# A change to a kernel

A Trainium2 kernel in raw Bass. Each change is traced through the code before it is run; then its result is given, and at the end why.

## The inputs

The reference program's inputs, by name, type and shape:

~~~text
x: float32 [128, 64, 768]
adj: bool [128, 64, 64]
L0_gnn_Wq: float32 [768, 768]
L0_gnn_bq: float32 [768]
L0_gnn_Wk: float32 [768, 768]
L0_gnn_bk: float32 [768]
L0_gnn_Wv: float32 [768, 768]
L0_gnn_bv: float32 [768]
L0_gnn_Wf: float32 [768, 768]
L0_gnn_bf: float32 [768]
L1_gnn_W: float32 [12, 768, 64]
L1_gnn_b: float32 [64]
L1_gnn_w_src: float32 [12, 64, 1]
L1_gnn_w_dst: float32 [12, 64, 1]
L1_gnn_H_w: float32 [768, 768]
L1_gnn_H_b: float32 [768]
~~~

## The kernel

This version passes the check below. Parts that the changes do not touch are left out, as marked.

~~~python
from contextlib import ExitStack
import concourse.bass as bass
import numpy as np
from concourse import mybir
F32 = mybir.dt.float32
F16 = mybir.dt.float16
BF16 = mybir.dt.bfloat16
U32 = mybir.dt.uint32
U8 = mybir.dt.uint8
ALU = mybir.AluOpType
ACT = mybir.ActivationFunctionType
AX_X = mybir.AxisListType.X
AX_XY = mybir.AxisListType.XY
MAX_OVER_PARTITIONS = bass.bass_isa.ReduceOp.max
P = 128
T = 2
# ... lines 17 to 19 left out
ALPHA = 0.2
# ... lines 21 to 26 left out
P_TOP = 2.0 ** 14
EXPONENT = 0x7F800000
TINY = 2.0 ** -100
WQ, WK, WV, WF, WL, WG = range(6)
# ... lines 31 to 46 left out
def build_two_layer_gnn(nc, x, adj, wq, bq, wk, bk, wv, bv, wf, bf, wl, b1, w_src, w_dst, wg, bg, out):
    G, N, C = x.shape
    KT = C // P
    H0, H1 = C // 128, w_src.shape[0]
    E1 = C // H1
    PARTS1 = 3 * H1
# ... lines 53 to 58 left out
    with ExitStack() as ctx:
        def sb(name, shape, dt=F32):
            return ctx.enter_context(nc.sbuf_tensor(name, shape, dt))
        def sem(name):
            return ctx.enter_context(nc.semaphore(name))
        pair_att = [ctx.enter_context(nc.psum_tensor(f"pair_att{t}", [P, 1024], F32)) for t in range(2)]
        pair_prj = [ctx.enter_context(nc.psum_tensor(f"pair_prj{t}", [P, 1024], F32)) for t in range(2)]
# ... lines 66 to 73 left out
        b1_row = sb("b1_row", [P, E1])
        bq_col = sb("bq_col", [P, KT])
        bk_col = sb("bk_col", [P, KT])
        ident = sb("ident", [P, P])
        ident_bf = sb("ident_bf", [P, P], BF16)
        in_graph = sb("in_graph", [P, 2])
        node_eye = sb("node_eye", [P, N], BF16)
        of_head = sb("of_head", [P, H1])
        of_graph = sb("of_graph", [P, 2])
        logit_lhs = sb("logit_lhs", [P, T, P], BF16)
        dst_terms = sb("dst_terms", [P, T, P], BF16)
        PAST_PARTS = T * 2 * PARTS1
        parts_place = sb("parts_place", [P, PAST_PARTS + P - 2 * PARTS1], BF16)
        parts = parts_place[:, 0:PAST_PARTS].rearrange("p (t s q) -> p t s q", t=T, s=2)
        rest = sb("rest", [P, T, 2, H1])
        neg_l1 = sb("neg_l1", [P, 1])
# ... lines 90 to 102 left out
        not_adj = sb("not_adj", [P, T, N], U8)
# ... lines 104 to 114 left out
        src_dst = sb("src_dst", [P, T, 2, H1])
# ... lines 116 to 126 left out
        h1v_hi, h1v_lo = split(0, "p (t c) -> p t c", t=T)
# ... lines 128 to 131 left out
        rows = tiles(13)
# ... lines 133 to 141 left out
        p1 = p1_place[:].rearrange("p (t a n) -> p t a n", t=T, a=H1)
# ... lines 143 to 148 left out
        pt1 = [halves(arena, 7 * C, a=H1), halves(p1_place, 0, a=H1)]
# ... lines 150 to 157 left out
        def gaps_in(flat):
            return flat.rearrange("p (s u n) -> p s u n", s=2, u=GAPS + H1)[:, :, 0:GAPS + H1:2, :]
        def gaps(first):
            return gaps_in(arena[:, first:first + SPREAD].bitcast(F16))
        h_lo = rows.rearrange("p t c -> p (t c)").bitcast(F16).rearrange("p (t s c) -> p t s c", t=T, s=2)[:, :, 0, :]
        h_hi_full = h_hi[:].rearrange("p t c -> p (t c)").bitcast(F32)
        bv_row = h_hi_full
        bv_hi, bv_lo = [p0_place[:].bitcast(F16)[:, n * C:(n + 1) * C].rearrange("p (k n) -> p k n", k=KT)
                        for n in range(2)]
        late_hi, late_lo = [w[:, WL:WG + 1].rearrange("p m k n -> p (m k n)").bitcast(F32) for w in (w_hi, w_lo)]
        spent = [w[:, WQ:WF + 1].rearrange("p m k n -> p (m k n)").bitcast(F32) for w in (w_hi, w_lo)]
        end_flat = w_lo[:, WQ].rearrange("p k n -> p (k n)")[:, 0:2 * SPREAD]
# ... lines 170 to 175 stand in the diff
            return [spent[n][:, u * C:(u + 1) * C] for u in range(first, first + 3)]
        def scratch(t, g):
            if is_end(g):
                return end_units(0, 3 * t) if g == GROUPS - 2 else end_units(1, 6 + 3 * t)
            return s1, s2, s3
# ... lines 181 to 195 left out
        logit_rhs = [s.bitcast(BF16)[:, 0:C] for s in (s2, s3)]
# ... lines 197 to 224 left out
        not_adj_made = sem("not_adj_made")
# ... lines 226 to 248 left out
        end_turned = sem("end_turned")
        end_hi = sem("end_hi")
        end_lo = sem("end_lo")
# ... lines 252 to 285 left out
        h_psum = sem("h_psum")
        h_hi_ready = sem("h_hi_ready")
        th_ready = sem("th_ready")
        h_ready = sem("h_ready")
        src_prod = sem("src_prod")
        dst_prod = sem("dst_prod")
        src_ready = sem("src_ready")
        dst_ready = sem("dst_ready")
        part1_ready = sem("part1_ready")
        rest_ready = sem("rest_ready")
        part2_ready = sem("part2_ready")
        parts_ready = sem("parts_ready")
        dst_terms_ready = sem("dst_terms_ready")
        lhs_psum = sem("lhs_psum")
        rhs_psum = sem("rhs_psum")
        logit_lhs_ready = sem("logit_lhs_ready")
        logit_rhs_ready = sem("logit_rhs_ready")
        g_psum = sem("g_psum")
        g_ready = sem("g_ready")
        gate_ready = sem("gate_ready")
        z_psum = sem("z_psum")
        z_ready = sem("z_ready")
        leaky_ready = sem("leaky_ready")
        masked1 = sem("masked1")
        max1_ready = sem("max1_ready")
        shifted1 = sem("shifted1")
        exp1_ready = sem("exp1_ready")
# ... lines 313 to 315 left out
        o_psum = sem("o_psum")
        o_norm = sem("o_norm")
        o_biased = sem("o_biased")
# ... lines 319 to 343 left out
        def _(sp):
# ... lines 345 to 378 left out
            def transpose_blocks(pt, e, landed):
                for g in range(2):
                    r = slice(N * g, N * g + N)
                    sp.dma_start_transpose(pt[:, :, r], e[r, (1 - g) * N:(1 - g) * N + 2 * C]).then_inc(landed, DMA)
            def one(i, now, mid, last, nxt):
                j, p = i - 1, i - 2
                first = isinstance(i, int) and i == 0
                tail, final = mid and not now, last and not mid
                def first_probabilities(g, zeroed):
                    after_held(sp, transposes_held, p1_gaps, zeroed)
                    after_held(sp, transposes_held, p1_hi_made, 2 * g + 1)
                    transpose_blocks(pt1[0][0], e1[0], pt1_hi_landed[0])
                    after_held(sp, transposes_held, p1_lo_made, 2 * g + 1)
                    transpose_blocks(pt1[0][1], e1[1], pt1_lo_landed[0])
                def second_probabilities():
                    sp.wait_ge(p1_hi_made, 2 * p + 2)
                    transpose_blocks(end_pt1[0], end_e1[0], pt1_hi_landed[1])
                    sp.wait_ge(p1_lo_made, 2 * p + 2)
                    transpose_blocks(end_pt1[1], end_e1[1], pt1_lo_landed[1])
                def store(g, t):
                    after_alone(sp, eye_made, y_ready, 2 * g + t + 1)
                    sp.dma_start(out_g[g, :, t, :], held(g)[:, t, :]).then_inc(out_stored, DMA)
# ... lines 401 to 410 stand in the diff
                    return
                second = isinstance(i, int) and i == 1
                def load_adjacency():
                    after_alone(sp, eye_made, not_adj_made, i)
# ... lines 415 to 417 left out
                if last:
                    after_held(sp, transposes_held, p1_hi_made, 2 * p + 2)
                    after_held(sp, transposes_held, sum1_ready, 2 * p + 1)
                    transpose_blocks(pt1[1][0], e1[0], pt1_hi_landed[1])
# ... lines 422 to 435 left out
                if nxt and not first:
                    after_alone(sp, eye_made, ht_landed[1], LANDED * (j + 1))
                    sp.dma_start(rows, x_g[i + 1]).then_inc(rows_loaded, DMA)
# ... lines 439 to 455 left out
                if mid:
                    first_probabilities(j, j + 1)
            steps(sp, one)
            sp.wait_ge(out_stored, 2 * DMA * GROUPS)
        @block.tensor
# ... lines 461 to 473 stand in the diff
                for c in range(3):
                    o = (3 * half + c) * P
                    if not whole:
                        pe.wait_ge(wq_ready, 3 * half + c + 1)
                    for k in range(KT):
                        for n, (a, b) in enumerate(((0, 0), (0, 1), (1, 0))):
                            mm = nc.tensor.matmul(pair[:, c * 256:(c + 1) * 256], weight(m, k, a)[:, o:o + P],
                                                  (ht0_hi, ht0_lo)[b][:, k, :],
                                                  start=(k == 0 and n == 0), stop=(k == KT - 1 and n == 2))
                mm.then_inc(done, 1)
            def transpose_rows(t, done):
                for k in range(KT):
                    mm = nc.tensor.transpose(pair_prj[t][:, k * P:(k + 1) * P], rows[:, t, k * P:(k + 1) * P], ident[:])
                mm.then_inc(done, 1)
            def attend1(t, g):
                for a in range(H1):
                    c = slice(a * E1, (a + 1) * E1)
                    pt1_hi, pt1_lo = pt1_of(t, g)
                    parts = ((pt1_hi, h1v_hi), (pt1_hi, h1v_lo), (pt1_lo, h1v_hi))
                    for n, (pt, hv) in enumerate(parts):
                        mm = nc.tensor.matmul(pair_att[t][:, c], pt[:, a, :], hv[:, t, c], start=(n == 0), stop=(n == 2))
                mm.then_inc(o_psum, 1)
            def bias_of_values():
# ... lines 497 to 499 left out
                for lo, hi in ((0, 512), (512, C)):
                    for k in range(KT):
                        for n, (a, b) in enumerate(((0, 0), (0, 1), (1, 0))):
                            mm = nc.tensor.matmul(pair_prj[1][:, lo:hi], (bv_hi, bv_lo)[a][:, k, :],
                                                  weight(WF, k, b)[:, lo:hi],
                                                  start=(k == 0 and n == 0), stop=(k == KT - 1 and n == 2))
                mm.then_inc(bv_psum, 1)
# ... lines 507 to 511 left out
            nc.tensor.matmul(pair_att[0][0:2, 0:P], w_top[:, WQ, :], ident[:], start=True, stop=True)\
# ... lines 513 to 515 left out
            nc.tensor.matmul(pair_att[0][:, 512:513], ones[0:2, :], wq_rows[0:2, :], start=True, stop=True)\
                .then_inc(wq_spread, 1)
            def one(i, now, mid, last, nxt):
                j, p = i - 1, i - 2
                first = isinstance(i, int) and i == 0
                first_mid = isinstance(i, int) and i == 1
# ... lines 522 to 533 stand in the diff
                        pe.wait_ge(ht_landed[1], LANDED * (j + 1))
# ... lines 535 to 541 stand in the diff
                    pe.wait_ge(k_ready, 2 * i + t + 1)
                    project_rows(WV, lambda a, k: (ht0_hi, ht0_lo)[a][:, k, t * P:(t + 1) * P], t,
                                 pair_prj[t], v_psum)
                def attend(t):
                    if t == 0:
                        pe.wait_ge(h_ready, 2 * p + 2)
# ... lines 548 to 550 left out
                def scores():
                    pe.wait_ge(k_ready, 2 * i + 2)
                    for t in range(T):
                        if last:
                            pe.wait_ge(o_norm, 2 * p + t + 1)
                        else:
                            after(pe, ct_ready, 2 * i - 1 + t)
                        for h in range(H0):
                            for g in range(2):
                                nodes = slice(t * P + g * N, t * P + (g + 1) * N)
                                mm = nc.tensor.matmul(pair_att[t][g * N:(g + 1) * N, h * N:(h + 1) * N],
                                                      qt[:, h, nodes], kt[:, h, nodes], start=True, stop=True)
                        mm.then_inc(s_psum, 1)
                def context(t):
# ... lines 565 to 568 left out
                    for h in range(H0):
                        for n, (v, pt) in enumerate(parts0):
                            for g in range(2):
                                r = slice(g * N, (g + 1) * N)
                                mm = nc.tensor.matmul(pair_att[t][:, 512 * g + h * N:512 * g + (h + 1) * N],
                                                      v[r, t, h * P:(h + 1) * P], pt[r, t * H0 + h, r],
                                                      start=(n == 0), stop=(n == 2))
                    mm.then_inc(ct_psum, 1)
                def project_gate(t, between=None):
                    if first_mid:
# ... lines 579 to 585 stand in the diff
                    pe.wait_ge(dst_terms_ready, j + 1)
                    pe.wait_ge(g_ready, 2 * j + 1)
                    for t in range(T):
                        mm = nc.tensor.matmul(pair_prj[0][:, 512 + t * N:512 + (t + 1) * N],
                                              dst_terms[:, t, :], node_eye[:], start=True, stop=True)
                    mm.then_inc(rhs_psum, 1)
                    for t in range(T):
                        mm = nc.tensor.matmul(pair_prj[0][:, t * P:(t + 1) * P],
                                              parts_place[:, t * 2 * PARTS1:t * 2 * PARTS1 + P], ident_bf[:],
                                              start=True, stop=True)
                    mm.then_inc(lhs_psum, 1)
                def logits():
                    for t in range(T):
                        pe.wait_ge(logit_lhs_ready, j + 1)
                        pe.wait_ge(logit_rhs_ready, 2 * j + t + 1)
                        if now:
                            pe.wait_ge(ct_ready, 2 * i + t + 1)
                        else:
                            pe.wait_ge(o_norm, 2 * p + t + 1)
                        for lo, hi in ((0, 512), (512, C)):
# ... lines 606 to 611 stand in the diff
                        pe.wait_ge(bf_folded, 1)
                    if mid and t == 0:
                        pe.wait_ge(logit_lhs_ready, j + 1)
                        pe.wait_ge(logit_rhs_ready, 2 * j + 2)
                    elif mid:
                        pe.wait_ge(g_ready, 2 * j + 2)
                    else:
                        pe.wait_ge(v_ready, 2 * i + t + 1)
# ... lines 620 to 636 stand in the diff
                        pe.wait_ge(ht_first, 2)
                    else:
                        pe.wait_ge(ht_landed[0], LANDED * i)
                    after(pe, x1_ready, 2 * i - 1)
                    project_columns(WQ, 0, pair_prj[0], q_psum, whole=not first)
                    after(pe, x1_ready, 2 * i)
                    project_columns(WQ, 1, pair_prj[1], q_psum, whole=not first)
# ... lines 644 to 684 left out
        def _(dve):
            made = [0]
            def scale(ins):
# ... lines 688 to 766 left out
            def biased_columns(half, pair, dst, bias, m, ready):
                nc.vector.scalar_tensor_tensor(
                    dst[:, 3 * half:3 * half + 3, :], pair[:, 0:C].rearrange("p (c n) -> p c n", c=3), col(w_undo, m),
                    bias[:, 3 * half:3 * half + 3].unsqueeze(2).broadcast_to([P, 3, 2 * P]),
                    ALU.mult, ALU.add).then_inc(ready, 1)
            def p1_low(t, g):
                dve.wait_ge(p1_hi_made, 2 * g + t + 1)
                if t == 0:
                    after(dve, p1_gaps, min(g + 1, GROUPS - 1) if isinstance(g, int) else g + 1)
                elif not is_end(g):
                    dve.wait_ge(pt1_lo_landed[0], GRAPHS * (g + 1))
                elif g == GROUPS - 1:
                    dve.wait_ge(pt1_lo_landed[1], GRAPHS * g)
                e_hi, e_lo = e1_of(t, g)
                nc.vector.scalar_tensor_tensor(blocks(e_lo), p1[:, t], P_TOP, blocks(e_hi), ALU.mult, ALU.subtract)\
                    .then_inc(p1_lo_made, 1)
            def sum_and_invert(t, g):
                n = 2 * g + t + 1
                dve.wait_ge(exp1_ready, n)
                nc.vector.tensor_reduce(sum1[:, t, :], p1[:, t], AX_X, ALU.add).then_inc(sum1_ready, 1)
                dve.wait_ge(sum1_ready, n)
                nc.vector.reciprocal(rinv1[:, t, :], sum1[:, t, :]).then_inc(rinv1_ready, 1)
                dve.wait_ge(rinv1_ready, n)
                nc.vector.tensor_scalar(rinv1[:, t, :], rinv1[:, t, :], col(w_undo, 7), None, ALU.mult)\
                    .then_inc(rinv1_scaled, 1)
            def heads1(ap):
                return ap.rearrange("p (a n) -> p a n", a=H1)
            def output_first(t, p):
                s1, s2, s3 = scratch(t, p)
                dve.wait_ge(rinv1_scaled, 2 * p + t + 1)
                dve.wait_ge(o_psum, 2 * p + t + 1)
# ... lines 798 to 803 stand in the diff
                nc.vector.tensor_scalar(s2, s1, 0.0, None, ALU.min).then_inc(o_min, 1)
            def output_elu(t, p):
                s1, s2, s3 = scratch(t, p)
                n = 2 * p + t + 1
                dve.wait_ge(o_exp, n)
                nc.vector.scalar_tensor_tensor(s1, s2, -1.0, s1, ALU.add, ALU.max).then_inc(elu_ready, 1)
                dve.wait_ge(elu_ready, n)
                dve.wait_ge(h_again, n)
                nc.vector.tensor_tensor(s2, s1, s3, ALU.subtract).then_inc(diff_ready, 1)
            def output_gated(t, p):
                s1, s2, s3 = scratch(t, p)
                n = 2 * p + t + 1
                dve.wait_ge(diff_ready, n)
                dve.wait_ge(gate_ready, n)
                nc.vector.scalar_tensor_tensor(s2, gate_of(p)[:, t, :], 1.0, s2, ALU.add, ALU.mult).then_inc(gated, 1)
                dve.wait_ge(gated, n)
                dve.wait_ge(h_added, n)
                nc.vector.scalar_tensor_tensor(held(p)[:, t, :], s2, 0.5, held(p)[:, t, :], ALU.mult, ALU.add)\
                    .then_inc(y_ready, 1)
            def output_last(t, p):
                output_elu(t, p)
                output_gated(t, p)
            dve.wait_ge(eye_made, 1)
            nc.vector.tensor_copy(ident_bf[:], ident[:]).then_inc(rows_marked, 1)
            nc.vector.tensor_reduce(of_head[:], ident[:, 0:3 * PARTS1].rearrange("p (q a) -> p a q", a=H1), AX_X,
                                    ALU.add).then_inc(rows_marked, 1)
            nc.vector.tensor_reduce(of_graph[:], ident[:, PARTS1:3 * PARTS1].rearrange("p (g q) -> p g q", g=2), AX_X,
                                    ALU.add).then_inc(rows_marked, 1)
# ... lines 832 to 857 left out
            def one(i, now, mid, last, nxt):
                j, p = i - 1, i - 2
                first = isinstance(i, int) and i == 0
                tail, final = mid and not now, last and not mid
# ... lines 862 to 916 left out
                def context_low(t):
                    dve.wait_ge(ct_hi_ready, 2 * i + t + 1)
                    for g in range(2):
                        lo = nc.vector.scalar_tensor_tensor(ct_lo[:, t, :, g * N:(g + 1) * N], context_of(t, g), 1.0 / P_TOP,
                                                            ct_hi[:, t, :, g * N:(g + 1) * N], ALU.mult, ALU.subtract)
                    lo.then_inc(ct_ready, 1)
                def keep_x1(t):
                    dve.wait_ge(bf_added, 2 * i + t + 1)
                    dve.wait_ge(f_psum, 2 * i + t + 1)
                    nc.vector.scalar_tensor_tensor(x1[:, t, :], pair_prj[t][:, 0:C], col(w_undo, WF), x1[:, t, :],
                                                   ALU.mult, ALU.add).then_inc(x1_ready, 1)
                def gate_argument(t):
                    dve.wait_ge(g_psum, 2 * j + t + 1)
                    nc.vector.scalar_tensor_tensor(gate_of(j)[:, t, :], pair_prj[t][:, 0:C], col(w_undo, WG),
                                                   bg_row[:], ALU.mult, ALU.add).then_inc(g_ready, 1)
                def split_source_and_target():
                    whole = src_dst[:].rearrange("p t s a -> p (t s) a")
                    left = rest[:].rearrange("p t s a -> p (t s) a")
                    part = parts.rearrange("p t s (k a) -> p (t s) k a", k=3)
                    dve.wait_ge(src_ready, 2 * j + 2)
                    dve.wait_ge(dst_ready, 2 * j + 2)
                    nc.vector.tensor_copy(part[:, :, 0, :], whole).then_inc(part1_ready, 1)
                    dve.wait_ge(part1_ready, j + 1)
                    nc.vector.tensor_tensor(left, whole, part[:, :, 0, :], ALU.subtract).then_inc(rest_ready, 1)
                    dve.wait_ge(rest_ready, j + 1)
                    nc.vector.tensor_copy(part[:, :, 1, :], left).then_inc(part2_ready, 1)
                    dve.wait_ge(part2_ready, j + 1)
                    nc.vector.tensor_tensor(part[:, :, 2, :], left, part[:, :, 1, :], ALU.subtract)\
                        .then_inc(parts_ready, 1)
                def spread_over_heads(t):
                    dve.wait_ge(rhs_psum, j + 1)
                    nc.vector.tensor_tensor(
                        logit_rhs[t].rearrange("p (a n) -> p a n", a=H1),
                        pair_prj[0][:, 512 + t * N:512 + (t + 1) * N].unsqueeze(1).broadcast_to([P, H1, N]),
                        of_head[:].unsqueeze(2).broadcast_to([P, H1, N]), ALU.mult)\
                        .then_inc(logit_rhs_ready, 1)
                def leak_and_mask(t):
                    n = 2 * j + t + 1
                    dve.wait_ge(z_ready, n)
                    nc.vector.scalar_tensor_tensor(p1[:, t], p1[:, t], ALPHA, p1[:, t], ALU.mult, ALU.max)\
                        .then_inc(leaky_ready, 1)
# ... lines 958 to 963 stand in the diff
                    nc.vector.tensor_reduce(max1[:, t, :], p1[:, t], AX_X, ALU.max).then_inc(max1_ready, 1)
                    dve.wait_ge(max1_ready, n)
                    nc.vector.tensor_tensor(p1[:, t], p1[:, t], max1[:, t, :].unsqueeze(2).broadcast_to([P, H1, N]),
                                            ALU.subtract).then_inc(shifted1, 1)
                def fold_bias():
                    dve.wait_ge(bf_loaded, DMA)
                    dve.wait_ge(bv_psum, 1)
                    nc.vector.scalar_tensor_tensor(bf_row[:], pair_prj[1][:, 0:C], col(w_undo, 6), bf_row[:],
                                                   ALU.mult, ALU.add).then_inc(bf_folded, 1)
                if first:
# ... lines 974 to 1010 left out
                    nc.vector.tensor_scalar(not_adj[:], adj_u8[:], -1.0, 1.0, ALU.mult, ALU.add)\
                        .then_inc(not_adj_made, 1)
                    scale_weight(WG)
                    return
                def end_variance(t):
# ... lines 1016 to 1023 left out
                    nc.vector.tensor_scalar(var_eps[1][:, t:t + 1], mean_var[1][:, t, 1:2], EPS, 1.0 / (HN * HN),
                                            ALU.add, ALU.mult).then_inc(end_var, 1)
                def end_offset(t):
                    dve.wait_ge(end_rstd, t + 1)
                    nc.vector.scalar_tensor_tensor(shift[1][:, t:t + 1], mean_var[1][:, t, 0:1], -1.0,
                                                   rstd[1][:, t:t + 1], ALU.mult, ALU.mult).then_inc(end_shift, 1)
# ... lines 1030 to 1079 stand in the diff
                    dve.wait_ge(x1_ready, 2 * j + 2)
                    variance(1, x1, j)
                    offset(1, j)
                if last:
                    p1_low(1, p)
                if now:
                    dve.wait_ge(q_psum, 2 * i + 1)
                    biased_columns(0, pair_prj[0], qt, bq_col, WQ, q_ready)
# ... lines 1088 to 1189 left out
        def _(act):
# ... lines 1191 to 1194 left out
            def high_weight(m, half):
                act.wait_ge(weight_scaled, m + 1)
                nc.scalar.activation(w_hi[:, m, :, columns(half)], staging[m][:, :, columns(half)], ACT.Copy,
                                     scale=w_scale[:, m:m + 1]).then_inc(weight_hi, 1)
            def relu_of_normal(dst, n, src, t):
                return nc.scalar.activation(dst[:, t, :], src[:, t, :], ACT.Relu, bias=shift[n][:, t:t + 1],
                                            scale=rstd[n][:, t:t + 1])
# ... lines 1202 to 1206 left out
            def p1_high(t, g):
                act.wait_ge(exp1_ready, 2 * g + t + 1)
                if t == 1 and not is_end(g):
                    act.wait_ge(p1_lo_made, 2 * g + 1)
                    act.wait_ge(pt1_hi_landed[0], GRAPHS * (g + 1))
                elif t == 1:
                    act.wait_ge(end_gaps, 1)
                    if g == GROUPS - 1:
                        act.wait_ge(p1_lo_made, 2 * g)
                        act.wait_ge(pt1_hi_landed[1], GRAPHS * g)
                nc.scalar.activation(blocks(e1_of(t, g)[0]), p1[:, t], ACT.Copy, scale=P_TOP).then_inc(p1_hi_made, 1)
            def exponentials1(t, g):
                act.wait_ge(shifted1, 2 * g + t + 1)
                nc.scalar.activation(p1[:, t], p1[:, t], ACT.Exp).then_inc(exp1_ready, 1)
            def h_from_kept(t, p):
# ... lines 1222 to 1224 left out
                nc.scalar.activation(scratch(t, p)[2], held(p)[:, t, :], ACT.Relu, bias=keep_shift[:, t:t + 1],
                                     scale=keep_rstd[:, t:t + 1]).then_inc(h_again, 1)
# ... lines 1227 to 1235 left out
            for t in range(T):
                relu_of_normal(rows, 0, rows, t).then_inc(rows_first, 1)
# ... lines 1238 to 1243 left out
            for c in range(KT):
                nc.scalar.activation(w_hi[:, WQ, :, chunk(c)], staging[WQ][:, :, chunk(c)], ACT.Copy,
                                     scale=w_scale[:, WQ:WQ + 1]).then_inc(wq_hi, 1)
# ... lines 1247 to 1256 left out
            def one(i, now, mid, last, nxt):
                j, p = i - 1, i - 2
                first = isinstance(i, int) and i == 0
                tail, final = mid and not now, last and not mid
                def high_values(t):
# ... lines 1262 to 1268 stand in the diff
                    elif t == 0:
                        after(act, diff_ready, 2 * p + 2)
                    else:
# ... lines 1272 to 1281 stand in the diff
                        hi = nc.scalar.activation(ct_hi[:, t, :, g * N:(g + 1) * N], context_of(t, g), ACT.Copy,
                                                  scale=1.0 / P_TOP)
                    hi.then_inc(ct_hi_ready, 1)
                def gate_tanh(t):
                    act.wait_ge(g_ready, 2 * j + t + 1)
                    nc.scalar.activation(gate_of(j)[:, t, :], gate_of(j)[:, t, :], ACT.Tanh, scale=0.5)\
                        .then_inc(gate_ready, 1)
                def logit_left():
# ... lines 1290 to 1295 stand in the diff
                        .then_inc(z_ready, 1)
# ... lines 1297 to 1303 stand in the diff
                    relu_of_normal(rows, 1, x1, t).then_inc(end_full, 1)
                if tail:
# ... lines 1306 to 1328 stand in the diff
                    output_exp(0, p)
                    output_exp(1, p)
                    return
                if last:
                    p1_high(1, p)
# ... lines 1334 to 1349 left out
                if now:
                    act.wait_ge(s_psum, 2 * i + 2)
                    nc.scalar.activation(gaps(19 * C), zero[:].unsqueeze(2).unsqueeze(3).broadcast_to([P, 2, GAPS, N]),
                                         ACT.Copy).then_inc(p0_gaps, 1)
# ... lines 1354 to 1398 left out
        def _(pool):
# ... lines 1400 to 1430 left out
            def one(i, now, mid, last, nxt):
                j, p = i - 1, i - 2
                first = isinstance(i, int) and i == 0
                tail, final = mid and not now, last and not mid
                def add_bias(t):
                    pool.wait_ge(o_norm, 2 * p + t + 1)
                    o = scratch(t, p)[0].rearrange("p (a n) -> p a n", a=H1)
                    nc.gpsimd.tensor_tensor(o, o, b1_row[:].unsqueeze(1).broadcast_to([P, H1, E1]), ALU.add)\
                        .then_inc(o_biased, 1)
                def add_h(t, g):
                    pool.wait_ge(h_again, 2 * g + t + 1)
                    nc.gpsimd.tensor_tensor(held(g)[:, t, :], held(g)[:, t, :], scratch(t, g)[2], ALU.add)\
                        .then_inc(h_added, 1)
# ... lines 1444 to 1447 left out
                def keep_scales():
                    pool.wait_ge(h_again, 2 * p + 2)
                    pool.wait_ge(end_shift, 2)
                    both = to_true[:].broadcast_to([P, T])
                    nc.gpsimd.tensor_tensor(keep_rstd[:], rstd[1][:], both, ALU.mult)
                    nc.gpsimd.tensor_tensor(keep_shift[:], shift[1][:], both, ALU.mult).then_inc(kept, 1)
# ... lines 1454 to 1460 left out
                def products(t):
# ... lines 1462 to 1465 left out
                    elif not tail:
                        pool.wait_ge(dst_ready, 2 * j + 1)
                    nc.gpsimd.tensor_tensor(by_src, th, src_row[:], ALU.mult).then_inc(src_prod, 1)
                    nc.gpsimd.tensor_tensor(by_dst, th, dst_row[:], ALU.mult).then_inc(dst_prod, 1)
                def target_terms():
                    pool.wait_ge(parts_ready, j + 1)
                    shape = [P, T, 2, PARTS1]
                    nc.gpsimd.tensor_tensor(
                        dst_terms[:, :, PARTS1:3 * PARTS1].rearrange("p t (g q) -> p t g q", g=2),
# ... lines 1475 to 1496 stand in the diff
                    power(1, j)
                if second:
                    pool.wait_ge(weight_ready, made_ready(WG, 1))
                    keep_copy()
                if last:
                    add_h(0, p)
                    add_bias(0)
                    add_bias(1)
# ... lines 1505 to 1518 left out
                if now:
# ... lines 1520 to 1522 left out
                    for t in range(T):
                        nc.gpsimd.tensor_tensor(x1[:, t, :], x1[:, t, :], bf_row[:], ALU.add).then_inc(bf_added, 1)
# ... lines 1525 to 1548 left out
~~~

## The check

Each version is built for the chip and then run in the instruction-level simulator with its race detector on. The run must end, and the outputs must be finite and agree with the reference within bounds. A version can fail by a data race, a semaphore race, a deadlock, NaN or inf, wrong values, a read of memory that it has not written, or a refusal by the build. The simulator fills memory that was never written with NaN and refuses most reads of bytes that still belong to an earlier tile.

## Change 1, to the kernel above

~~~diff
--- before.py
+++ after.py
@@ -170,6 +170,8 @@
         end_e1 = [end_flat[:, n * SPREAD:(n + 1) * SPREAD] for n in range(2)]
         end_pt1 = halves(arena, 17 * C, a=H1)
         end_gate = spent[1][:, 3 * C:5 * C].rearrange("p (t c) -> p t c", t=T)
+        end_p = [[v.rearrange("p a n -> p (a n)")[:, 0:C].rearrange("p (a n) -> p a n", a=H1) for v in pt]
+                 for pt in (pt1[0], end_pt1)]
         def is_end(g):
             return isinstance(g, int) and g >= GROUPS - 2
         def end_units(n, first):
@@ -401,10 +403,8 @@
                 if tail:
                     second_probabilities()
                     store(p, 0)
-                    first_probabilities(j, j)
                     return
                 if final:
-                    second_probabilities()
                     store(p - 1, 1)
                     store(p, 0)
                     store(p, 1)
@@ -461,13 +461,14 @@
         def _(pe):
             def weight(m, k, part):
                 return (w_hi, w_lo)[part][:, m, k, :]
-            def project_rows(m, lhs, t, pair, done, between=None):
-                for lo, hi in ((0, 512), (512, C)) if between is None else ((512, C), (0, 512)):
+            WIDE_FIRST, NARROW_FIRST = ((0, 512), (512, C)), ((512, C), (0, 512))
+            def project_rows(m, lhs, t, pair, done, between=None, pieces=WIDE_FIRST):
+                for lo, hi in pieces:
                     for k in range(KT):
                         for n, (a, b) in enumerate(((0, 0), (0, 1), (1, 0))):
                             mm = nc.tensor.matmul(pair[:, lo:hi], lhs(a, k), weight(m, k, b)[:, lo:hi],
                                                   start=(k == 0 and n == 0), stop=(k == KT - 1 and n == 2))
-                    if lo and between is not None:
+                    if between is not None and (lo, hi) == pieces[0]:
                         between()
                 mm.then_inc(done, 1)
             def project_columns(m, half, pair, done, whole=True):
@@ -522,12 +523,11 @@
                 tail, final = mid and not now, last and not mid
                 def end_transpose(t):
                     pe.wait_ge(end_full, t + 1)
-                    pe.wait_ge(z_ready, 2 * p + t + 1)
                     for k in range(KT):
-                        mm = nc.tensor.transpose(pair_att[t][:, k * P:(k + 1) * P], rows[:, t, k * P:(k + 1) * P],
+                        mm = nc.tensor.transpose(pair_prj[t][:, k * P:(k + 1) * P], rows[:, t, k * P:(k + 1) * P],
                                                  ident[:])
                     mm.then_inc(end_turned, 1)
-                def project_h(t):
+                def project_h(t, between=None):
                     if tail:
                         pe.wait_ge(end_lo, t + 1)
                     else:
@@ -535,7 +535,7 @@
                     if now:
                         pe.wait_ge(v_ready, 2 * i + t + 1)
                     project_rows(WL, lambda a, k: (ht1_hi, ht1_lo)[a][:, k, t * P:(t + 1) * P], t,
-                                 pair_prj[t], h_psum)
+                                 pair_prj[t], h_psum, between)
                 def project_v(t):
                     if first:
                         pe.wait_ge(weight_ready, made_ready(WV, 1))
@@ -579,7 +579,7 @@
                         pe.wait_ge(weight_ready, made_ready(WG, 1))
                     pe.wait_ge(h_ready, 2 * j + t + 1)
                     project_rows(WG, lambda a, k: (ht1_hi, ht1_lo)[a][:, k, t * P:(t + 1) * P], t,
-                                 pair_prj[t], g_psum, between)
+                                 pair_prj[t], g_psum, between, WIDE_FIRST if between is None else NARROW_FIRST)
                 def logit_operands():
                     if first_mid:
                         pe.wait_ge(rows_marked, 5 + T)
@@ -606,6 +606,40 @@
                             mm = nc.tensor.matmul(pair_att[t][:, lo:hi], logit_lhs[:, t, :],
                                                   logit_rhs[t][:, lo:hi], start=True, stop=True)
                         mm.then_inc(z_psum, 1)
+                def end_operands(t):
+                    pe.wait_ge(dst_terms_ready, j + t + 1)
+                    pe.wait_ge(o_norm, 2 * p + t + 1)
+                    nc.tensor.matmul(pair_att[t][:, 512:512 + N], dst_terms[:, t, :], node_eye[:], start=True, stop=True)\
+                        .then_inc(rhs_psum, 1)
+                    nc.tensor.matmul(pair_att[t][0:PARTS1, 0:P], parts[:, t, 0, :], ident_bf[:], start=True,
+                                     stop=True).then_inc(lhs_psum, 1)
+                def end_logits(t):
+                    pe.wait_ge(logit_lhs_ready, j + t + 1)
+                    pe.wait_ge(logit_rhs_ready, 2 * j + t + 1)
+                    for lo, hi in ((0, 512), (512, C)):
+                        mm = nc.tensor.matmul(pair_att[t][:, lo:hi], logit_lhs[:, t, :], logit_rhs[t][:, lo:hi],
+                                              start=True, stop=True)
+                    mm.then_inc(z_psum, 1)
+                def end_turn(t):
+                    pe.wait_ge(exp1_ready, 2 * j + t + 1)
+                    for a in range(H1):
+                        for g in range(2):
+                            r = slice(g * N, (g + 1) * N)
+                            mm = nc.tensor.matmul(pair_att[t][r, a * N:(a + 1) * N], p1[r, t, a, :], ident[r, r],
+                                                  start=True, stop=True)
+                    mm.then_inc(end_turned, 1)
+                def end_attend(t):
+                    pe.wait_ge(h_ready, 2 * p + t + 1)
+                    pe.wait_ge(end_lo, T + t + 1)
+                    hi, lo = end_p[t]
+                    for a in range(H1):
+                        c = slice(a * E1, (a + 1) * E1)
+                        for n, (pt, hv) in enumerate(((hi, h1v_hi), (hi, h1v_lo), (lo, h1v_hi))):
+                            for g in range(2):
+                                r = slice(g * N, (g + 1) * N)
+                                mm = nc.tensor.matmul(pair_att[t][r, c], pt[r, a, :], hv[r, t, c], start=(n == 0),
+                                                      stop=(n == 2))
+                    mm.then_inc(o_psum, 1)
                 def project_output(t):
                     pe.wait_ge(ct_ready, 2 * i + t + 1)
                     if first and t == 1:
@@ -620,17 +654,20 @@
                     project_rows(WF, lambda a, k: (ct_hi, ct_lo)[a][:, t, k, :], t, pair_prj[t], f_psum)
                 if tail:
                     end_transpose(0)
-                    pe.wait_ge(end_lo, 1)
                     attend(0)
-                    end_transpose(1)
-                    project_h(0)
-                    pe.wait_ge(end_lo, 2)
+                    project_h(0, between=lambda: end_transpose(1))
                     attend(1)
                     project_h(1)
-                    project_gate(0)
-                    logit_operands()
-                    logits()
-                    project_gate(1)
+                    end_operands(0)
+                    project_gate(0, between=lambda: end_logits(0))
+                    end_operands(1)
+                    project_gate(1, between=lambda: end_logits(1))
+                    end_turn(0)
+                    end_turn(1)
+                    return
+                if final:
+                    end_attend(0)
+                    end_attend(1)
                     return
                 if now:
                     if first:
@@ -798,6 +835,11 @@
                 nc.vector.tensor_tensor(heads1(s1), heads1(pair_att[t][:, 0:C]),
                                         rinv1[:, t, :].unsqueeze(2).broadcast_to([P, H1, E1]), ALU.mult)\
                     .then_inc(o_norm, 1)
+            def output_biased(t, p):
+                dve.wait_ge(o_norm, 2 * p + t + 1)
+                o = heads1(scratch(t, p)[0])
+                nc.vector.tensor_tensor(o, o, b1_row[:].unsqueeze(1).broadcast_to([P, H1, E1]), ALU.add)\
+                    .then_inc(o_biased, 1)
             def output_min(t, p):
                 s1, s2, s3 = scratch(t, p)
                 dve.wait_ge(o_biased, 2 * p + t + 1)
@@ -958,6 +1000,40 @@
                     after_alone(dve, eye_made, leaky_ready, n)
                     nc.vector.copy_predicated(p1[:, t], not_adj[:, t, :].unsqueeze(1).broadcast_to([P, H1, N]),
                                               neg_l1[:].unsqueeze(2).broadcast_to([P, H1, N])).then_inc(masked1, 1)
+                def end_split(t):
+                    whole, left = src_dst[:, t], rest[:, t]
+                    part = parts[:, t].rearrange("p s (k a) -> p s k a", k=3)
+                    dve.wait_ge(src_ready, 2 * j + t + 1)
+                    dve.wait_ge(dst_ready, 2 * j + t + 1)
+                    nc.vector.tensor_copy(part[:, :, 0, :], whole).then_inc(part1_ready, 1)
+                    dve.wait_ge(part1_ready, j + t + 1)
+                    nc.vector.tensor_tensor(left, whole, part[:, :, 0, :], ALU.subtract).then_inc(rest_ready, 1)
+                    dve.wait_ge(rest_ready, j + t + 1)
+                    nc.vector.tensor_copy(part[:, :, 1, :], left).then_inc(part2_ready, 1)
+                    dve.wait_ge(part2_ready, j + t + 1)
+                    nc.vector.tensor_tensor(part[:, :, 2, :], left, part[:, :, 1, :], ALU.subtract)\
+                        .then_inc(parts_ready, 1)
+                def end_spread(t):
+                    dve.wait_ge(rhs_psum, j + t + 1)
+                    nc.vector.tensor_tensor(logit_rhs[t].rearrange("p (a n) -> p a n", a=H1),
+                                            pair_att[t][:, 512:512 + N].unsqueeze(1).broadcast_to([P, H1, N]),
+                                            of_head[:].unsqueeze(2).broadcast_to([P, H1, N]), ALU.mult)\
+                        .then_inc(logit_rhs_ready, 1)
+                def end_leak(t):
+                    dve.wait_ge(z_ready, 2 * j + t + 1)
+                    nc.vector.scalar_tensor_tensor(p1[:, t], p1[:, t], ALPHA, p1[:, t], ALU.mult, ALU.max)\
+                        .then_inc(leaky_ready, 1)
+                def end_mask(t):
+                    if t == 0:
+                        dve.wait_ge(not_adj_made, j + 1)
+                    dve.wait_ge(leaky_ready, 2 * j + t + 1)
+                    nc.vector.copy_predicated(p1[:, t], not_adj[:, t, :].unsqueeze(1).broadcast_to([P, H1, N]),
+                                              neg_l1[:].unsqueeze(2).broadcast_to([P, H1, N])).then_inc(masked1, 1)
+                def end_probabilities_low(t):
+                    dve.wait_ge(end_hi, T + t + 1)
+                    hi, lo = end_p[t]
+                    nc.vector.scalar_tensor_tensor(lo, heads1(pair_att[t][:, 0:C]), P_TOP, hi, ALU.mult, ALU.subtract)\
+                        .then_inc(end_lo, 1)
                 def shift1(t):
                     n = 2 * j + t + 1
                     dve.wait_ge(masked1, n)
@@ -1030,50 +1106,53 @@
                 def end_low(t):
                     dve.wait_ge(end_hi, t + 1)
                     nc.vector.tensor_tensor(ht1_lo[:, :, t * P:(t + 1) * P],
-                                            pair_att[t][:, 0:C].rearrange("p (k n) -> p k n", k=KT),
+                                            pair_prj[t][:, 0:C].rearrange("p (k n) -> p k n", k=KT),
                                             ht1_hi[:, :, t * P:(t + 1) * P], ALU.subtract).then_inc(end_lo, 1)
                 if tail:
                     end_low(0)
                     end_offset(1)
                     p1_low(1, p)
                     sum_and_invert(0, p)
-                    end_low(1)
                     output_first(0, p)
                     sum_and_invert(1, p)
                     output_min(0, p)
-                    output_last(0, p)
+                    end_low(1)
+                    output_elu(0, p)
                     h_low(0)
                     output_first(1, p)
+                    output_gated(0, p)
                     h_source(0)
                     h_target(0)
+                    end_split(0)
+                    end_spread(0)
                     output_min(1, p)
                     h_low(1)
+                    end_leak(0)
                     h_source(1)
                     h_target(1)
-                    split_source_and_target()
-                    gate_argument(0)
-                    spread_over_heads(0)
-                    spread_over_heads(1)
-                    output_elu(1, p)
-                    dve.wait_ge(not_adj_made, j + 1)
-                    leak_and_mask(0)
+                    end_split(1)
+                    end_mask(0)
+                    end_spread(1)
                     shift1(0)
-                    leak_and_mask(1)
-                    p1_low(0, j)
+                    end_leak(1)
+                    end_mask(1)
                     shift1(1)
                     sum_and_invert(0, j)
+                    end_probabilities_low(0)
+                    gate_argument(0)
+                    end_probabilities_low(1)
+                    sum_and_invert(1, j)
+                    output_elu(1, p)
                     output_gated(1, p)
-                    p1_low(1, j)
                     gate_argument(1)
-                    sum_and_invert(1, j)
                     return
                 if final:
-                    output_first(0, p)
-                    output_min(0, p)
+                    for t in range(T):
+                        output_first(t, p)
+                        output_biased(t, p)
+                        output_min(t, p)
                     output_elu(0, p)
-                    output_first(1, p)
                     output_gated(0, p)
-                    output_min(1, p)
                     output_last(1, p)
                     return
                 if mid:
@@ -1262,7 +1341,7 @@
                     act.wait_ge(v_psum, 2 * i + t + 1)
                     nc.scalar.activation(vals_hi[:, t, :], pair_prj[t][:, 0:C], ACT.Copy, scale=VS)\
                         .then_inc(v_hi_ready, 1)
-                def h_parts(t):
+                def h_tanh(t):
                     act.wait_ge(h_psum, 2 * j + t + 1)
                     if tail:
                         pass
@@ -1272,10 +1351,14 @@
                         act.wait_ge(dst_prod, 2 * j + 1)
                     nc.scalar.activation(tanh_scratch(t, j)[0], pair_prj[t][:, 0:C], ACT.Tanh, scale=w_undo[:, WL:WL + 1])\
                         .then_inc(th_ready, 1)
+                def h_high(t):
                     if tail:
                         act.wait_ge(o_psum, 2 * p + t + 1)
                     nc.scalar.activation(h1v_hi[:, t, :], pair_prj[t][:, 0:C], ACT.Copy, scale=HV)\
                         .then_inc(h_hi_ready, 1)
+                def h_parts(t):
+                    h_tanh(t)
+                    h_high(t)
                 def context_high(t):
                     act.wait_ge(ct_psum, 2 * i + t + 1)
                     for g in range(2):
@@ -1290,6 +1373,14 @@
                     act.wait_ge(lhs_psum, j + 1)
                     nc.scalar.activation(logit_lhs[0:PARTS1].rearrange("p t n -> p (t n)"),
                                          pair_prj[0][0:PARTS1, 0:T * P], ACT.Copy).then_inc(logit_lhs_ready, 1)
+                def end_logit_left(t):
+                    act.wait_ge(lhs_psum, j + t + 1)
+                    nc.scalar.activation(logit_lhs[0:PARTS1, t, :], pair_att[t][0:PARTS1, 0:P], ACT.Copy)\
+                        .then_inc(logit_lhs_ready, 1)
+                def end_probabilities_high(t):
+                    act.wait_ge(end_turned, T + t + 1)
+                    nc.scalar.activation(end_p[t][0], pair_att[t][:, 0:C].rearrange("p (a n) -> p a n", a=H1), ACT.Copy,
+                                         scale=P_TOP).then_inc(end_hi, 1)
                 def logits_out(t):
                     act.wait_ge(z_psum, 2 * j + t + 1)
                     nc.scalar.activation(p1[:, t], pair_att[t][:, 0:C].rearrange("p (a n) -> p a n", a=H1), ACT.Copy)\
@@ -1297,7 +1388,7 @@
                 def end_high(t):
                     act.wait_ge(end_turned, t + 1)
                     nc.scalar.activation(ht1_hi[:, :, t * P:(t + 1) * P],
-                                         pair_att[t][:, 0:C].rearrange("p (k n) -> p k n", k=KT), ACT.Copy)\
+                                         pair_prj[t][:, 0:C].rearrange("p (k n) -> p k n", k=KT), ACT.Copy)\
                         .then_inc(end_hi, 1)
                 def end_normalise(t):
                     act.wait_ge(end_shift, t + 1)
@@ -1306,23 +1397,26 @@
                     end_high(0)
                     p1_high(1, p)
                     end_normalise(1)
-                    end_high(1)
                     h_from_kept(0, p)
                     h_from_kept(1, p)
                     output_exp(0, p)
-                    h_parts(0)
-                    h_parts(1)
+                    end_high(1)
+                    h_tanh(0)
+                    h_high(0)
+                    h_tanh(1)
+                    end_logit_left(0)
+                    h_high(1)
+                    logits_out(0)
                     output_exp(1, p)
-                    gate_tanh(0)
-                    logit_left()
-                    logits_out(0)
+                    end_logit_left(1)
                     logits_out(1)
                     h_from_kept(0, j)
+                    exponentials1(0, j)
                     h_from_kept(1, j)
-                    exponentials1(0, j)
-                    p1_high(0, j)
                     exponentials1(1, j)
-                    p1_high(1, j)
+                    end_probabilities_high(0)
+                    end_probabilities_high(1)
+                    gate_tanh(0)
                     gate_tanh(1)
                     return
                 if final:
@@ -1475,22 +1569,28 @@
                         parts[:, :, 1, :].unsqueeze(2).broadcast_to(shape),
                         in_graph[:].unsqueeze(1).unsqueeze(3).broadcast_to(shape), ALU.mult)\
                         .then_inc(dst_terms_ready, 1)
+                def end_target_terms(t):
+                    pool.wait_ge(parts_ready, j + t + 1)
+                    shape = [P, 2, PARTS1]
+                    nc.gpsimd.tensor_tensor(
+                        dst_terms[:, t, PARTS1:3 * PARTS1].rearrange("p (g q) -> p g q", g=2),
+                        parts[:, t, 1, :].unsqueeze(1).broadcast_to(shape), in_graph[:].unsqueeze(2).broadcast_to(shape),
+                        ALU.mult).then_inc(dst_terms_ready, 1)
                 if tail:
                     end_power(1)
                     add_bias(0)
+                    keep_scales()
                     add_h(0, p)
+                    add_h(1, p)
                     products(0)
                     add_bias(1)
+                    end_target_terms(0)
                     products(1)
-                    target_terms()
-                    add_h(1, p)
-                    keep_scales()
+                    end_target_terms(1)
                     add_h(0, j)
                     add_h(1, j)
                     return
                 if final:
-                    add_bias(0)
-                    add_bias(1)
                     return
                 second = isinstance(i, int) and i == 1
                 if mid:
~~~

### Trace

1. Hunks in order.
- Setup: `end_p` views the first C elements of each half of `pt1[0]` and `end_pt1` as (H1, N).
- SP: tail drops `first_probabilities(j, j)`; final drops `second_probabilities()`.
- PE: `project_rows` gains `pieces`; `end_transpose` moves from `pair_att[t]` to `pair_prj[t]` and drops the `z_ready` wait; `project_h` gains `between`; new `end_operands`, `end_logits`, `end_turn`, `end_attend`; tail and final are reordered.
- DVE: `output_biased`, per-t `end_split`, `end_spread`, `end_leak`, `end_mask`, `end_probabilities_low`; new orders.
- ACT: `h_parts` is cut into `h_tanh` and `h_high`; new `end_logit_left`, `end_probabilities_high`; new order.
- Pool: `end_target_terms`; `keep_scales` and `add_h(1, p)` move earlier; final does nothing.

2. Shapes. `h*N` blocks, `KT = C // P` and `H1*N = C` fit C=768, N=64, H1=12, E1=64, PARTS1=36. In the tail i=GROUPS, j=GROUPS-1, p=GROUPS-2; in final p=GROUPS-1.

3. Does `end_transpose` into `pair_prj[t]` hit unread data? It waits `end_full` t+1, made by ACT from normalised `x1`, whose statistics follow `keep_x1`, the reader of the last `pair_prj[t]` projection. The previous group's logit operands in `pair_prj[0]` were covered by `project_output`, which waits `logit_lhs_ready` j+1 and `logit_rhs_ready` 2j+2, and its gate by `g_ready`. The old bank contents are consumed.

4. The dropped `z_ready` wait guarded `pair_att[t]`, which `attend(t)` now writes first. Its input probabilities come from `p1`, which came from `logits_out`, shift and exp for group p. The landed waits of `attend` lie in lines 548-550, left out; a transposed probability cannot exist before z was read.

5. `project_h(0, between=...)`: the wide piece goes to bank 0 of `pair_prj[0]`, then `end_transpose(1)` writes `pair_prj[1]`, then the narrow piece goes to bank 1. `end_lo` ≥ 1 precedes, so `end_low(0)` has read `pair_prj[0]`. `project_h(1)` waits `end_lo` ≥ 2. No overlap.

6. Counters used twice per tail. Earlier groups left `rhs_psum`, `lhs_psum`, `parts_ready`, `dst_terms_ready` and `logit_lhs_ready` at j; the tail raises them to j+1 and j+2, as the waits `j + t + 1` ask. `end_turned`, `end_hi` and `end_lo` reach 2 from the transposes, then 3 and 4 for `T + t + 1`. Each has one incrementing engine.

7. `o_biased` gets two incrementers: Pool through the tail, DVE in final. DVE passes `output_min(1, p)` in the tail, which waits for Pool's last increment (2p+2), before its own first one. The sets cannot mix.

8. Operands. `end_operands(t)` waits `o_norm` 2p+t+1, so `pair_att[t]` is drained. The target product goes to columns 512:576 (bank 1) and the transposed parts to [0:36, 0:128] (bank 0). `end_spread` reads bank 1 and `end_logit_left` bank 0, different banks. `end_logits(t)` waits for both increments before overwriting. The stationary `parts[:, t, 0, :]` is [128, 36], giving the 36 rows ACT copies; rows 36:108 of `dst_terms` are written by `end_target_terms` and the other rows are as before.

9. `logit_rhs` uses `s2`, `s3`. `scratch(t, p)` is in end units for p=GROUPS-2, so the output chain does not touch them. Could `products(1)` scratch overlap `s2`, now that `end_spread(0)` runs before it? `tanh_scratch` is left out; the printed `if tail: pass` for both t suggests separate per-t storage. This stays open, not a finding.

10. Deadlock walk.
- DVE `end_low(1)` needs `end_high(1)`, which follows `output_exp(0, p)` on ACT, which needs `output_min(0, p)`, already issued; it also needs `end_transpose(1)`, needing `end_offset(1)`, earlier on DVE.
- `end_split(0)` needs `products(0)`; Pool before it waits only for `end_var` 2, `h_again` 2p+2, `end_shift` 2, `o_norm` 2p+1 and `th_ready`.
- `end_spread(0)` needs `end_operands(0)`, hence `end_target_terms(0)`, after `add_bias(1)`, which needs `output_first(1, p)`, earlier on DVE.
- `h_low(1)` needs `h_high(1)`, after `end_logit_left(0)`, after `end_operands(0)`.
- `end_leak(0)` needs `end_logits(0)`, inside `project_gate(0)`, which needs `h_low(0)`.
- `end_spread(1)` needs `end_operands(1)`, after `project_gate(0)`; `end_leak(1)` needs `logits_out(1)`, after `output_exp(1, p)`, whose `output_min(1, p)` is earlier.
- The closing calls run exp, turn, high, low, gate argument, tanh. No cycle appears.

11. `p1` reuse: `logits_out(1)` overwrites p's values. Its z needs `end_spread(1)`, after `p1_low(1, p)` and `sum_and_invert(1, p)` on DVE; `p1_low(1, p)` itself waits for `p1_hi_made` 2p+2, which `p1_high(1, p)` raises. Ordered. `rinv1[:, t]` is rewritten after `end_spread(t)`, whose `rhs_psum` wait covers `output_first(t, p)`, since `end_operands(t)` waits for `o_norm` 2p+t+1 before it raises `rhs_psum`.

12. `end_turn`: lhsT `p1[r, t, a, :]` [64, 64], rhs `ident[r, r]`, both F32, giving out[key, query] on partitions r. It waits `exp1_ready` 2j+t+1, so z was read. The two g blocks use different row tiles in one bank. The Trainium skill's PSUM page warns about row tiles sharing a bank, but its measured collision is within one bank × quadrant; g=0 writes partitions 0-63 and g=1 writes 64-127, so quadrants are disjoint.

13. `end_attend`: lhsT [64 keys, 64 queries], rhs `hv[r, t, c]`; out is [queries, E1]. Starts at n=0 for g=0 and g=1 clear bits only in their own quadrants, per the PSUM page's zero region; each a closes before the next starts. Column 512 begins a=8, so no piece crosses a bank. `end_lo` 3+t covers both `end_p` halves and the reads of `pair_att[t]`.

14. `end_p` writes: `pt1[0]` and `end_pt1` were last read by `attend(0)` and `attend(1)` of p, before `end_turn` on PE; ACT waits `end_turned` T+t+1. No transpose of group j now lands there, since both removed SP calls were its only writers. Every element read is written: 12*64 = 768. Scale is P_TOP in high and low, as in `p1_high` and `p1_low`.

15. `h1v_hi` is overwritten after `o_psum` 2p+t+1; `h_low(t)` on DVE follows `output_first(t, p)` for t=1, and for t=0 too. `project_gate(t)` overwrites `pair_prj[t]` after `h_ready` 2j+t+1, and `gate_argument(t)` reads it later with no further writer.

16. `keep_scales` waits `h_again` 2p+2, so both `h_from_kept(·, p)` reads of the old scales are over, and `end_shift` 2. `output_gated(0, p)` still gets `h_added` 2p+1.

17. Gate reuse: `gate_argument(0)` comes after `output_gated(0, p)` and `gate_argument(1)` after `output_gated(1, p)`, so even a shared gate buffer would hold.

18. Weighing: no printed line gives a fault. The riskiest new access is the write of `end_p` and its half-array reads in `end_attend`, closed by `pe.wait_ge(end_lo, T + t + 1)`. The remaining doubt is `tanh_scratch` and row tiles in one bank. The forecast is a pass.

Verdict before the run: it passes the check (chance of passing: 79 in 100).

### Result

The version passed the check. It also gave the right result on a Trainium2 chip.

## Why change 1 passed

A near version failed with a data race:

~~~text
PsumBankConflict: PSUM bank conflict (core 0): DVE READ(pair_att0) and the earlier PE WRITE(pair_att0) both use PSUM bank 1, partitions 0-31, and nothing orders them: the earlier instruction is PE instruction #21672 and engine DVE is only synchronized with PE instructions through #21671.
Prior Instruction I-3131 :  PE Matmult out=[dt.float32@pair_att0_set+832:[[1024, 36], [1, 128]]] in=[dt.bfloat16@ident_bf_set:[[128, 128], [1, 128]], dt.bfloat16@parts_place_set:[[200, 128], [1, 36]]] start_tensor_calc=True stop_tensor_calc=True tile_size=(128, 64) tile_position=(0, 0)  update:S[lhs_psum]++1
[cut]
~~~

From that version to this one:

~~~diff
--- before.py
+++ after.py
@@ -609,12 +609,12 @@
                 def end_operands(t):
                     pe.wait_ge(dst_terms_ready, j + t + 1)
-                    nc.tensor.matmul(pair_att[t][:, C:C + N], dst_terms[:, t, :], node_eye[:], start=True, stop=True)\
+                    pe.wait_ge(o_norm, 2 * p + t + 1)
+                    nc.tensor.matmul(pair_att[t][:, 512:512 + N], dst_terms[:, t, :], node_eye[:], start=True, stop=True)\
                         .then_inc(rhs_psum, 1)
-                    nc.tensor.matmul(pair_att[t][0:PARTS1, C + N:C + N + P], parts[:, t, 0, :], ident_bf[:], start=True,
+                    nc.tensor.matmul(pair_att[t][0:PARTS1, 0:P], parts[:, t, 0, :], ident_bf[:], start=True,
                                      stop=True).then_inc(lhs_psum, 1)
                 def end_logits(t):
                     pe.wait_ge(logit_lhs_ready, j + t + 1)
                     pe.wait_ge(logit_rhs_ready, 2 * j + t + 1)
-                    pe.wait_ge(o_norm, 2 * p + t + 1)
                     for lo, hi in ((0, 512), (512, C)):
                         mm = nc.tensor.matmul(pair_att[t][:, lo:hi], logit_lhs[:, t, :], logit_rhs[t][:, lo:hi],
@@ -1017,5 +1017,5 @@
                     dve.wait_ge(rhs_psum, j + t + 1)
                     nc.vector.tensor_tensor(logit_rhs[t].rearrange("p (a n) -> p a n", a=H1),
-                                            pair_att[t][:, C:C + N].unsqueeze(1).broadcast_to([P, H1, N]),
+                                            pair_att[t][:, 512:512 + N].unsqueeze(1).broadcast_to([P, H1, N]),
                                             of_head[:].unsqueeze(2).broadcast_to([P, H1, N]), ALU.mult)\
                         .then_inc(logit_rhs_ready, 1)
@@ -1376,5 +1376,5 @@
                 def end_logit_left(t):
                     act.wait_ge(lhs_psum, j + t + 1)
-                    nc.scalar.activation(logit_lhs[0:PARTS1, t, :], pair_att[t][0:PARTS1, C + N:C + N + P], ACT.Copy)\
+                    nc.scalar.activation(logit_lhs[0:PARTS1, t, :], pair_att[t][0:PARTS1, 0:P], ACT.Copy)\
                         .then_inc(logit_lhs_ready, 1)
                 def end_probabilities_high(t):
~~~

It could most easily have broken in `end_operands(t)`. Its first matmul increments `rhs_psum`, which releases `end_spread(t)` on DVE, while the second matmul is still to run.

In this version the second matmul writes `pair_att[t][0:PARTS1, 0:P]`, bank 0, and DVE reads `pair_att[t][:, 512:512 + N]`, bank 1. Their banks differ, so that pair needs no order. Columns 0:P held the attention output, so `pe.wait_ge(o_norm, 2 * p + t + 1)` now stands before both matmuls.

The near version wrote `C:C + N` (768:832) and `C + N:C + N + P` (832:960), both in bank 1 (columns 512:1024). The message's write at offset 832, 36 partitions by 128, with `update:S[lhs_psum]`, is that second matmul. DVE was synchronized through #21671, and the write is #21672. The message does not name the DVE instruction; it is likely `end_spread(0)`, which waits only for `rhs_psum`.

The deciding rule, that unordered accesses by two engines to one bank and quadrant conflict even at different columns, comes from the message and from the Trainium skill's page on PSUM. The near version on a chip: not run.

The trace in hindsight. The forecast was right. Step 8 decided it: it set the target product in bank 1, the transposed parts in bank 0, and tied both to `o_norm`.

One phrase there is false: "rows 36:108 of `dst_terms`". `end_target_terms` writes entries 36:108 of its last axis; they become rows of the product.

Step 10's "Pool before it waits only for" rests partly on left-out lines: the body of `end_power` and four lines of `products` are not printed. Step 9's `tanh_scratch` doubt, step 14's reliance on the unseen `pt1_of`, and step 4's on the waits of `attend` were open too. The passing check found no fault from any of them. Step 9's "now that `end_spread(0)` runs before it" is not supported: no printed line orders `end_spread(0)` on DVE before `products(1)` on Pool, so the two may overlap.

Step 12's row-tile doubt is settled for this run by the right chip result; partitions 0-63 and 64-127 share no quadrant. Step 2's sizes agree with the message: 832 = 768 + 64, and stride 200 = 144 + 128 - 72.

To carry over. When two TensorE results with separate semaphores share a PSUM tensor, compute the 512-column fp32 bank of each: a reader released by the first must not touch the bank and quadrants that the second is still writing.
